# A change to a kernel

A Trainium2 kernel in Tile. Each change is traced through the code before it is run; then its result is given, and at the end why.

## The inputs

From the reference program:

~~~python
kernel_name = 'mk_gnn_resnorm_d1_gnn_r8_2b60a8'
~~~

The reference program's inputs, by name, type and shape:

~~~text
x: float32 [1250, 512]
src: int32 [40000]
dst: int32 [40000]
edge_attr_3: float32 [40000, 3]
edge_weight: float32 [40000]
L0_gnn_W1: float32 [128, 128]
L0_gnn_b1: float32 [128]
L0_gnn_W2: float32 [20, 384]
L0_gnn_b2: float32 [384]
L0_gnn_W3: float32 [128, 384]
L0_gnn_b3: float32 [384]
L0_gnn_U: float32 [128, 128]
L0_gnn_V: float32 [128, 128]
L0_gnn_Wu1: float32 [256, 128]
L0_gnn_bu1: float32 [128]
L0_gnn_Wu2: float32 [128, 384]
L0_gnn_bu2: float32 [384]
~~~

## The kernel

This version passes the check below. Parts that the changes do not touch are left out, as marked.

~~~python
import itertools
import math
from contextlib import ExitStack
import numpy as np
import concourse.bass as bass
import concourse.tile as tile
from concourse import mybir
from concourse._compat import with_exitstack
F32 = mybir.dt.float32
F16 = mybir.dt.float16
BF16 = mybir.dt.bfloat16
F32R = mybir.dt.float32r
# ... lines 13 to 16 left out
PSUM = bass.MemoryType.PSUM
# ... lines 18 to 20 left out
R_CUT = 1.4415
N_RBF = 20
EPS = 1e-05
MAGIC = 12582912.0
TWO_PI = float(np.nextafter(np.float32(2.0 * math.pi), np.float32(0.0)))
NORM = 0.5 * math.sqrt(2.0 / R_CUT)
FEAT = 32
BIAS_ROWS = 65
# ... lines 29 to 31 left out
CPG = 4
SHARE = 16
MARGIN = 8
WIN = SHARE + 2 * MARGIN
GSPAN = CPG * SHARE
REACH = GSPAN - SHARE + WIN
KEPT = P - 2 * MARGIN
LOW = 256
PARTS = 5
# ... lines 41 to 71 left out
):
# ... lines 73 to 80 left out
    sh = Shared()
    sh.x, sh.src, sh.dst, sh.edge_attr, sh.edge_weight, sh.out = (
        x, src, dst, edge_attr, edge_weight, out,
    )
    sh.n_nodes, sh.width, sh.n_edges, sh.NB, sh.tail = n_nodes, width, n_edges, NB, tail
    sh.NCH, sh.NGR, sh.NCP = NCH, NGR, NCP
    const = ctx.enter_context(tc.tile_pool(name="const", bufs=1))
    fields = ctx.enter_context(tc.tile_pool(name="fields", bufs=1))
    sh.counts = fields.tile([P, NB, NGR * GSPAN + REACH - GSPAN], F16, name="counts")
    edges = sh.counts.rearrange("s a n -> s (a n)")[:NCP, : 10 * CHUNK].bitcast(F32)
    sh.att_r, sh.src_r, sh.wgt_r = (
        edges[:, a * CHUNK : (a + n) * CHUNK] for a, n in ((0, 3), (3, 1), (4, 1))
    )
# ... lines 94 to 108 left out
    def numbers(shape, pattern, base, step, name):
# ... lines 110 to 130 left out
    sh.nodes = const.tile([P, NB * width], F32, name="nodes")
    sh.xt = sh.nodes.rearrange("p (b f) -> p b f", f=width)
# ... lines 133 to 144 left out
    sh.more = const.tile([P, 3 * size], F32, name="more")
    sh.rooms = [
        t[:, k * size : (k + 1) * size].rearrange("p (t f) -> p t f", t=CPG)
        for t, n in ((sh.more, 3), (sh.nodes, 2)) for k in range(n)
    ]
# ... lines 150 to 156 left out
    sh.w1_sb = load(nc.sync, w1, [C, C], "w1_sb")
# ... lines 158 to 162 left out
    sh.b1_sb = load(nc.sync, b1.rearrange("(p o) -> p o", o=1), [C, 1], "b1_sb")
# ... lines 164 to 166 left out
    sh.w3_sb = load(nc.sync, w3, [C, V], "w3_sb")
# ... lines 168 to 179 left out
    sh.ones_r = const.tile([BIAS_ROWS, P], BF16, name="ones_r")
# ... lines 181 to 207 left out
    half_n = numbers([P, N_RBF], [[1, N_RBF]], 1, 0, "half_n")
    sh.w2_sb = w2_sb
    sh.b3, sh.bu2 = b3, bu2
    nc.gpsimd.tensor_scalar(half_n, half_n, 0.5, None, op0=ALU.mult)
    sh.sel = const.tile([P, 2, P], F32, name="sel")
    for k in range(2):
        nc.gpsimd.tensor_scalar(sh.sel[:, k, :], lane, place[:, k : k + 1], None, op0=ALU.is_equal)
    sh.number = const.tile([P, 2 * P], F16, name="number")
    nc.gpsimd.iota(
        sh.number, pattern=[[1, 2 * P]], base=0, channel_multiplier=0,
        allow_small_or_imprecise_dtypes=True,
    )
    sh.basis = const.tile([P, TPC * CPG, FEAT], F32, name="basis")
    nc.gpsimd.memset(sh.basis[:, :, N_RBF:], 0.0)
    nc.gpsimd.memset(sh.basis[:, :, N_RBF], 1.0)
    sh.node_x = const.tile([P, width], F32, name="node_x")
    nc.gpsimd.memset(sh.node_x, 0.0)
    nc.gpsimd.memset(sh.att_r[unfilled:, :], 0.0)
    sh.shifts = const.tile([P, 16], F32, name="shifts")
    for k, shift in enumerate((MAGIC, -MAGIC, NORM, -0.5 + 0.5 / LOW, -0.5 + 0.5 / P)):
        nc.gpsimd.memset(sh.shifts[:, k : k + 1], shift)
    sh.ones, sh.ident, sh.lane, sh.part, sh.half_n = ones, ident, lane, part, half_n
    sh.carried = fields.tile([P, NGR, TPC * CPG, CARRY], F32, name="carried")
    sh.attr, sh.local = sh.carried[:, :, :, :3], sh.carried[:, :, :, 3]
    sh.weight = fields.tile([P, NGR, TPC * CPG], F32, name="weight")
    sh.src_i = fields.tile([P, NGR, TPC * CPG], I32, name="src_i")
    sh.src_f = fields.tile([P, NGR, TPC * CPG], F32, name="src_f")
    sh.table1 = tc.dram_tile([NB * P, V + 2 * C], F32, name="table1")
    sh.table2 = tc.dram_tile([NB * P, width], F32, name="table2")
# ... lines 237 to 246 left out
    sh.turn_tiles = turn_tiles
    sh.h_t = const.tile([C, NB * P], F32, name="h_t")
    by_block = sh.h_t.rearrange("c (b p) -> c b p", p=P)
    def turn_s(blocks):
# ... lines 251 to 255 left out
        nc.scalar.copy(s_t[:, :n], tp[:, :n])
        return s_t[:, :n]
    def inner_layer(s_t, blocks):
        step = blocks[1] - blocks[0]
        hp = ps_front.tile([C, 4 * P], F32, name="pp", bufs=4)[:, : len(blocks) * P]
        nc.tensor.matmul(hp, sh.w1_sb, s_t, start=True, stop=True)
        nc.scalar.activation(
            by_block[:, blocks[0] : blocks[-1] + 1 : step, :],
            hp.rearrange("c (b p) -> c b p", p=P), AF.Silu, bias=sh.b1_sb,
        )
    sh.bias = const.tile([BIAS_ROWS, V + 2 * C], BF16, name="bias")
    def part_bias(engine, left, cols):
        engine.tensor_copy(sh.bias[:, cols], left[:BIAS_ROWS])
        engine.tensor_sub(left[:BIAS_ROWS], left[:BIAS_ROWS], sh.bias[:, cols])
        for row in range(32, BIAS_ROWS, 32):
            engine.tensor_copy(sh.bias[row : row + 1, cols], left[row : row + 1])
        low_row = slice(BIAS_ROWS - 1, BIAS_ROWS)
        engine.tensor_sub(sh.bias[low_row, cols], left[low_row], sh.bias[low_row, cols])
    sh.part_bias = part_bias
# ... lines 275 to 279 left out
    def make_rows(blocks):
        for b in blocks:
            pp = ps_front.tile([P, 4 * P], F32, name="pp", bufs=4)[:, :V]
            nc.tensor.matmul(pp, sh.ones_r, sh.bias[:, :V], start=True, stop=False)
            nc.tensor.matmul(pp, by_block[:, b, :], sh.w3_sb, start=False, stop=True)
            table_row(nc, sh, pp, b, places_of_rows[b])
    assert NB == 10
# ... lines 287 to 292 left out
    nc.gpsimd.tensor_scalar(sh.src_r, sh.src_r.bitcast(I32), float(MARGIN), None, op0=ALU.add)
# ... lines 294 to 308 left out
    nc.vector.tensor_scalar(ends[:, 1:2], ends[:, 1:2], float(WIN - 1), None, op0=ALU.is_gt)
# ... lines 310 to 313 left out
    n_first = TPC * CPG
# ... lines 315 to 320 left out
    nc.scalar.copy(
        sh.basis[:, :, N_RBF + 1 : N_RBF + 4].rearrange("p (i j) k -> p k j i", j=CPG),
        by_row[:, : 3 * n_first].rearrange("p (k j i) -> p k j i", k=3, j=CPG),
# ... lines 324 to 335 left out
    tc.add_manual_dep(
        whole.ins, counted.ins.name,
        mybir.DependencyInfo(mybir.DependencyClass.Sync, mybir.DependencyReason.DATA),
        reason="so that the last rows land first",
# ... lines 340 to 347 left out
    for i in range(GROUP):
        nc.sync.dma_start(w2_sb[i * FEAT : i * FEAT + N_RBF, :V], w2)
    nc.sync.dma_start(
        w2_sb.rearrange("(i q) f -> i q f", q=FEAT)[:, N_RBF, :V],
        b2.rearrange("(o f) -> o f", o=1).to_broadcast([GROUP, V]),
    )
    sh.u_sb = load(nc.sync, u, [C, C], "u_sb")
    sh.v_sb = load(nc.sync, v, [C, C], "v_sb")
    sh.wu1_sb = load(nc.sync, wu1.rearrange("(h p) f -> p h f", p=C), [C, 2, C], "wu1_sb")
    sh.bu1_sb = load(nc.sync, bu1.rearrange("(p o) -> p o", o=1), [C, 1], "bu1_sb")
    sh.wu2_sb = load(
        nc.sync, wu2.rearrange("p (h c) -> p h c", c=C)[:, first_last, :], [C, 2, C], "wu2_sb"
    )
# ... lines 361 to 372 left out
def load_nodes(engine, sh, to, first, end, cols, at=0):
# ... lines 374 to 383 left out
def turns(nc, rbf, r, half_n, n):
    ratio = rbf.tile([P, n], F32, name="ratio")
    nc.vector.tensor_scalar(ratio, r, 1.0 / R_CUT, 1.0, op0=ALU.mult, op1=ALU.min)
    turn = rbf.tile([P, n, N_RBF + 1], F32, name="turn")
    nc.vector.tensor_mul(
        turn[:, :, :N_RBF],
        ratio[:, :, None].to_broadcast([P, n, N_RBF]),
        half_n[:, None, :].to_broadcast([P, n, N_RBF]),
    )
    nc.vector.tensor_scalar(turn[:, :, N_RBF], ratio, 0.5, 0.25, op0=ALU.mult, op1=ALU.add)
    whole = rbf.tile([P, n, N_RBF + 1], F32, name="whole")
# ... lines 395 to 397 left out
def waves(nc, rbf, turn, n):
    wave = rbf.tile([P, n, N_RBF + 1], F32, name="wave")
    nc.scalar.activation(wave, turn, AF.Sin, scale=TWO_PI)
    return wave
def damp(nc, rbf, r, wave, basis, n):
    inv = rbf.tile([P, n], F32, name="inv")
    nc.vector.reciprocal(inv, r)
    nc.vector.scalar_tensor_tensor(inv, r, R_CUT, inv, op0=ALU.is_lt, op1=ALU.mult)
    cut = rbf.tile([P, n], F32, name="cut")
    nc.vector.tensor_scalar(cut, wave[:, :, N_RBF], NORM, NORM, op0=ALU.mult, op1=ALU.add)
    nc.vector.tensor_mul(cut, cut, inv)
    nc.vector.tensor_mul(
        basis[:, :, :N_RBF],
        wave[:, :, :N_RBF],
        cut[:, :, None].to_broadcast([P, n, N_RBF]),
    )
def second_table(tc, sh):
# ... lines 415 to 418 left out
    ) as two, tc.tile_pool(name="ps_upd", bufs=1, space=PSUM) as ps_upd:
# ... lines 420 to 425 left out
        for b in range(NB):
# ... lines 427 to 431 left out
            nc.scalar.copy(s_t[:, b, :], tp[:, 3, :])
# ... lines 433 to 440 left out
            nc.scalar.copy(vu[:, b, :], vu_p.rearrange("p i c -> p (i c)"))
# ... lines 442 to 447 left out
            nc.scalar.copy(vv[:, b, :], vv_flat)
# ... lines 449 to 454 left out
        for b in range(NB):
# ... lines 456 to 463 left out
            nc.scalar.activation(h_t, hp, AF.Silu, bias=sh.bu1_sb)
# ... lines 465 to 472 left out
            nc.vector.tensor_mul(
                row[:, :V].rearrange("p (c k) -> p c k", k=3),
                vu[:, b, :].rearrange("p (c k) -> p c k", k=3),
                s13[:, 0, :, None].to_broadcast([P, C, 3]),
# ... lines 477 to 485 left out
def normalize(tc, sh, pool, row, y, low, high, node):
# ... lines 487 to 491 left out
    scale = pool.tile([P, 1], F32, name="scale")
    nc.vector.tensor_scalar(scale, moments[:, 1:2], EPS, None, op0=ALU.add)
    nc.scalar.activation(scale, scale, AF.Sqrt)
    nc.vector.reciprocal(scale, scale)
    nc.vector.tensor_scalar(
        y, row, moments[:, 0:1], scale, op0=ALU.subtract, op1=ALU.mult
# ... lines 498 to 500 left out
def first_table(tc, sh):
# ... lines 502 to 505 left out
    ) as two, tc.tile_pool(name="ps_node", bufs=2, space=PSUM) as ps_node:
        s_t = one.tile([C, NB * P], F32)
        h_t = one.tile([C, NB * P], F32)
        for b0 in range(0, NB, 4):
# ... lines 510 to 517 left out
            nc.scalar.activation(h_t[:, cols], hp[:, : n * P], AF.Silu, bias=sh.b1_sb)
        for b in range(NB):
            pp = ps_node.tile([P, V], F32)
            nc.tensor.matmul(pp, sh.ones_r, sh.bias[:, :V], start=True, stop=False)
            nc.tensor.matmul(pp, h_t[:, b * P : (b + 1) * P], sh.w3_sb, start=False, stop=True)
            table_row(nc, sh, pp, b, two.tile([P, V + 2 * C], F32, name="row"))
def table_row(nc, sh, pp, b, row):
    nc.scalar.copy(row[:, V:], pp[:, C:])
    nc.vector.tensor_mul(
        row[:, :V].rearrange("p (k c) -> p k c", k=3),
        sh.xt[:, b, :V].rearrange("p (c k) -> p k c", k=3),
        pp[:, None, :C].to_broadcast([P, 3, C]),
    )
    nc.sync.dma_start(sh.table1[b * P : (b + 1) * P, :], row)
def windowed(tc, sh):
    nc = tc.nc
    NB, NGR, NCH, width = sh.NB, sh.NGR, sh.NCH, sh.width
    lane, ident = sh.lane, sh.ident
    last_rows = sh.n_edges - (NCH - 1) * CHUNK
    NP = NB * P
# ... lines 538 to 544 stand in the diff
    def lanes(g, i, j):
        c = g * CPG + j
        if c >= NCH:
            return 0
        n = CHUNK if c < NCH - 1 else last_rows
        return max(0, min(P, n - i * P))
    batches = [(g, i) for g in range(NGR) for i in range(TPC) if lanes(g, i, 0)]
    NT = len(batches)
    def tiles(g, i):
        return [j for j in range(CPG) if lanes(g, i, j)]
    def runs(g, i):
        out = []
        for j in tiles(g, i):
            if out and lanes(g, i, out[-1][-1]) == lanes(g, i, j):
                out[-1].append(j)
            else:
                out.append([j])
        return [(slice(js[0], js[-1] + 1), len(js), lanes(g, i, js[0])) for js in out]
    def group_rows(g):
        return max(j + 1 for j in range(CPG) if lanes(g, 0, j)) * WIN
# ... lines 565 to 572 left out
    ) as pool, tc.manual_schedule(), ExitStack() as banks:
        number = sh.number
        turn = pool.tile([P, 2, EPG, N_RBF], F32, name="turn", bufs=1)
# ... lines 576 to 578 left out
        NE = NGR * EPG
        every = sh.weight.rearrange("p g t -> p (g t)")
        inv = pool.tile([P, V], F32, name="vv", bufs=1)[:, :NE]
        ratio = pool.tile([P, NE], F32, name="ratio", bufs=1)
        quarter = pool.tile([P, 1], F32, name="quarter", bufs=1)
        eps = pool.tile([P, 1], F32, name="eps", bufs=1)
        rooted = pool.tile([P, 1], F32, name="rooted", bufs=1)
        fade = pool.tile([P, NE], F32, name="fade", bufs=1)
        src_f = sh.src_f.rearrange("p g t -> p (g t)")
        low = pool.tile([P, NE], F32, name="low", bufs=1)
        worth, less = every, src_f
# ... lines 590 to 600 stand in the diff
            nc.vector.scalar_tensor_tensor(
                inv[:, cols], every[:, cols], R_CUT, inv[:, cols], op0=ALU.is_lt, op1=ALU.mult
            )
            nc.vector.tensor_mul(fade[:, cols], fade[:, cols], inv[:, cols])
        def floors(to, k, size):
            for shift, scale, of in ((k, 1.0 / size, src_f), (0, 1.0, to), (1, 1.0, to)):
                yield nc.scalar.activation(
                    to, of, AF.Identity, bias=sh.shifts[:, shift : shift + 1], scale=scale
                )
        def split_sources():
            nc.vector.scalar_tensor_tensor(worth, part, -2.0, low, op0=ALU.mult, op1=ALU.add)
            nc.vector.scalar_tensor_tensor(
                low, low, float(P), src_f, op0=ALU.mult, op1=ALU.subtract
            )
            nc.scalar.activation(
                less, worth, AF.Identity, bias=-1.0, scale=1.0 - PACK
            )
            nc.scalar.activation(
                worth, worth, AF.Identity, bias=1.0, scale=PACK - 1.0
            )
            nc.vector.scalar_tensor_tensor(
                column, part[:, :, None].to_broadcast([P, NE, 2]), float(WIN),
                sh.local.rearrange("p g t -> p (g t)")[:, :, None].to_broadcast([P, NE, 2]),
                op0=ALU.mult, op1=ALU.add,
            )
        sums = {1: pool.tile([P, width], F32, name="sums_1", bufs=2)}
# ... lines 627 to 633 stand in the diff
            g, i = batches[t]
            rows_t = next(rooms)
            for j in tiles(g, i):
                n = lanes(g, i, j)
                got = nc.gpsimd.indirect_dma_start(
                    out=rows_t[:n, j, :],
                    out_offset=None,
                    in_=sh.table1,
                    in_offset=bass.IndirectOffsetOnAxis(
                        ap=sh.src_i[:n, g, i * CPG + j : i * CPG + j + 1], axis=0
                    ),
                )
                if behind is not None and j == 0:
                    tc.add_manual_dep(
                        got.ins, behind.ins.name, sync,
                        reason="so that rows come while PE is ahead of DVE",
                    )
            clear_rest(t, rows_t, nc.gpsimd)
            rows_of[t] = rows_t
        def make_turns(g, n, part):
            shape = [P, n, EPG, N_RBF]
            args = turn[:, :n].rearrange("p g t n -> p (g t n)")
            if part == 0:
# ... lines 657 to 663 stand in the diff
                    cols = slice(k * N_RBF * EPG, (k + 1) * N_RBF * EPG)
                    at_whole = width + k * N_RBF * EPG
                    whole = sh.h_t[:, at_whole : at_whole + N_RBF * EPG]
                    nc.vector.tensor_scalar(
                        whole, args[:, cols], MAGIC, MAGIC, op0=ALU.add, op1=ALU.subtract
                    )
                    nc.vector.tensor_sub(args[:, cols], args[:, cols], whole)
# ... lines 671 to 683 stand in the diff
            for k in range(0, n, EPG):
                fading[g + k // EPG] = fades_at[:, k : k + EPG]
        def carry(g):
            nc.scalar.copy(basis[:, :, N_RBF + 1 : N_RBF + 1 + CARRY], sh.carried[:, g])
        def carry_places(g):
            nc.scalar.copy(basis[:, :, N_RBF + CARRY], sh.carried[:, g, :, 3])
        def make_basis(g):
            nc.vector.tensor_mul(
                basis[:, :, :N_RBF],
                turn[:, (g + 1) % 2 if g else 0],
                fading.pop(g)[:, :, None].to_broadcast([P, EPG, N_RBF]),
            )
        def turn_basis(g):
            tp = work()
            for i in range(TPC):
                nc.tensor.transpose(
                    tp[:, i * P : (i + 1) * P],
                    basis[:, i * CPG : (i + 1) * CPG, :].rearrange("p t f -> p (t f)"), ident,
                )
            turned[g] = pool.tile([P, TPC, P], F32, name="basis_t", bufs=2)
            nc.scalar.copy(turned[g].rearrange("p i e -> p (i e)"), tp)
        def clear_rest(t, tile, engine=nc.vector):
# ... lines 706 to 710 left out
        def make_hot(t):
            g, i = batches[t]
            hots[t] = pool.tile([P, CPG, WIN], F32, name="hot", bufs=2)
            clear_rest(t, hots[t])
            for js, n, m in runs(g, i):
                e = i * CPG + js.start
                shape = [m, n, WIN]
                nc.vector.tensor_tensor(
                    hots[t][:m, js, :],
                    lane[:m, None, :WIN].to_broadcast(shape),
                    factors_of(t, js)[:m, :, V + 3 : V + 4].to_broadcast(shape),
                    op=ALU.is_equal,
                )
        def make_spread(t):
            g, i = batches[t]
            spread[t] = pool.tile([P, CPG, 3, WIN], F32, name="spread", bufs=2)
            clear_rest(t, spread[t])
            for js, n, m in runs(g, i):
                e = i * CPG + js.start
                shape = [m, n, 3, WIN]
                nc.vector.tensor_mul(
                    spread[t][:m, js],
                    hots[t][:m, js, None, :].to_broadcast(shape),
                    factors_of(t, js)[:m, :, V : V + 3, None].to_broadcast(shape),
                )
        def distances(t):
            g, i = batches[t]
            onehots[t] = pool.tile([P, CPG, P], F16, name="one", bufs=3)
            for j in tiles(g, i):
                e = g * EPG + i * CPG + j
                nc.scalar.activation(
                    onehots[t][:, j, :], number[:, :P], AF.Abs, bias=low[:, e : e + 1]
                )
        def mark_sources(t):
            g, i = batches[t]
            for j in tiles(g, i):
                e = g * EPG + i * CPG + j
                one = onehots[t][:, j, :]
                nc.scalar.activation(
                    one, one, AF.Relu, scale=less[:, e : e + 1], bias=worth[:, e : e + 1]
# ... lines 751 to 753 left out
        def new_banks(name, sizes):
            factor_banks.close()
            banks.push(factor_banks)
            of = factor_banks.enter_context(tc.tile_pool(name=name, bufs=1, space=PSUM))
            return [
                of.tile([P, n, BANK], F32, name=f"{name}_{k}") for k, n in enumerate(sizes)
            ]
        def factors_of(t, js):
            return made_in[t][:, js]
        def edge_factors(t):
            g, i = batches[t]
            for j in tiles(g, i):
                rows = slice(j * FEAT, j * FEAT + N_RBF + 1 + CARRY)
                made = nc.tensor.matmul(
# ... lines 768 to 778 stand in the diff
            msg = rows_of.pop(t)
            make_hot(t)
            for js, n, m in runs(g, i):
                nc.vector.tensor_mul(msg[:m, js, V:], msg[:m, js, V:], factors_of(t, js)[:m, :, C:V])
            make_spread(t)
            for js, n, m in runs(g, i):
                nc.vector.tensor_mul(
                    msg[:m, js, :V].rearrange("p t (k c) -> p t k c", k=3),
                    msg[:m, js, :V].rearrange("p t (k c) -> p t k c", k=3),
# ... lines 788 to 794 stand in the diff
            pair = pool.tile([P, CPG, PARTS * WIN], F16, name="pair", bufs=2)
# ... lines 796 to 810 stand in the diff
            if i == 0:
                aggs[g] = ps_sum.tile([P, width], F32, name="agg")
            agg, msg, js = aggs[g], msgs.pop(t), tiles(g, i)
            for j in js:
                nc.tensor.matmul(
                    agg[j * WIN : (j + 1) * WIN, :], hots[t][:, j, :],
                    msg[:, j, :width], start=(i == 0), stop=False, skip_group_check=True,
                )
            for c in range(3):
                for j in js:
                    nc.tensor.matmul(
                        agg[j * WIN : (j + 1) * WIN, c * C : (c + 1) * C],
# ... lines 823 to 826 left out
        def count_links(t):
            g, i = batches[t]
            if i == 0:
                adjs[g] = all_links
            adj, one, pair, js = adjs[g], onehots.pop(t), pairs.pop(t), tiles(g, i)
            to = adj[:, : PARTS * REACH].rearrange("s (p n) -> s p n", n=REACH)
            if i == 0 and g:
                nc.tensor.matmul(
                    to[:, :, : REACH - GSPAN], ident, passed.pop(g),
                    start=True, stop=False, skip_group_check=True,
                )
            for j in js:
                m = lanes(g, i, j)
                at = j * SHARE
                nc.tensor.matmul(
                    to[:, :, at : at + WIN], one[:m, j, :],
                    pair[:m, j, :].rearrange("e (p n) -> e p n", n=WIN),
# ... lines 844 to 846 left out
        def close_group(g):
            agg, rows = aggs.pop(g), group_rows(g)
            if g % 2 == 0:
                assert rows == P
                sums[g] = pool.tile([P, width], F32, name="sums_0", bufs=1)
                nc.scalar.copy(sums[g], agg)
            else:
                own = min(rows, KEPT)
                nc.scalar.copy(sums[g][:own, :], agg[:own, :])
            if g < NGR - 1:
                close_links(g)
            if g % 2 and g + 2 < NGR:
                assert rows == P
                sums[g + 2] = pool.tile([P, width], F32, name="sums_1", bufs=2)
                nc.scalar.copy(sums[g + 2][P - WIN :, :], agg[P - WIN :, :])
        def clear_unused(g):
            rows = group_rows(g)
            if rows < KEPT:
                assert rows == P - WIN
                nc.vector.memset(sums[g][rows:KEPT, :], 0.0)
        def close_links(g):
            adj = links(g)
            if g + 1 < NGR:
                passed[g + 1] = pool.tile([P, PARTS, REACH - GSPAN], F32, name="passed", bufs=1)
                nc.scalar.copy(passed[g + 1], adj[:, :, GSPAN:])
            high = pool.tile([P, PARTS, GSPAN], F32, name="high", bufs=1)
            nc.scalar.activation(
                high, adj[:, :, :GSPAN], AF.Identity, scale=1.0 / PACK, bias=sh.shifts[:, 0:1]
            )
            nc.scalar.activation(kept(g, 1), high, AF.Identity, bias=sh.shifts[:, 1:2])
        def kept(g, h):
            return by_group[:, h, :, g * GSPAN : (g + 1) * GSPAN]
        def low_counts(g):
            nc.vector.scalar_tensor_tensor(
                kept(g, 0), kept(g, 1), -PACK, links(g)[:, :, :GSPAN], op0=ALU.mult, op1=ALU.add
            )
            del adjs[g]
        passed = {}
        def reach(g):
            return tiles(g, 0)[-1] * SHARE + WIN
        def links(g):
            return adjs[g][:, : PARTS * REACH].rearrange("s (p n) -> s p n", n=REACH)[:, :, : reach(g)]
        x1s = {}
        blks = {}
        def sum_block(b, k):
            if k == 0:
                blks[b] = (
                    work() if b < NB - 1 else ps_sum.tile([P, BANK], F32, name="begun")
                )
            nc.tensor.matmul(
                blks[b], sh.sel[:, k, :], sums.pop(2 * b + k), start=(k == 0), stop=(k == 1)
# ... lines 898 to 912 left out
        def after_factors(got):
            tc.add_manual_dep(
                got.ins, made.ins.name, sync, reason="so that transfers spread over the batches"
# ... lines 916 to 921 left out
        def take_block(b):
            blk, xb = blks.pop(b), node_x
# ... lines 924 to 938 left out
        def turn_nodes(b):
# ... lines 940 to 945 left out
            nc.scalar.copy(x_t.rearrange("p i n -> p (i n)"), tp)
            upd[b] = [x_t]
        def times_u(b):
            x_t = upd[b][0]
            vu_p = work() if b < NB - 1 else ps_sum.tile([P, BANK], F32, name="adj")
# ... lines 951 to 955 left out
            nc.scalar.copy(vu, vu_p[:, :V])
            upd[b].insert(1, vu)
        def times_uv(b):
            x_t = upd[b][0]
            vv_p = work() if b < NB - 1 else ps_sum.tile([P, BANK], F32, name="begun")
# ... lines 961 to 967 left out
            if b < NB - 1:
                vv = pool.tile([P, V], F32, name="vv", bufs=1)
                nc.scalar.copy(vv, vv_p[:, :V])
# ... lines 971 to 976 left out
        def add_parts(b):
            flat = upd[b].pop()
# ... lines 979 to 982 left out
            upd[b].append(total)
        def lengths(b):
            square = upd[b].pop()
# ... lines 986 to 990 left out
            upd[b].append(tp)
        def ready_root():
            nc.scalar.activation(rooted, quarter, AF.Sqrt)
        def ready_curve():
            nc.scalar.activation(rooted, quarter, AF.Silu)
        def root(b):
            tp = upd[b].pop()
            n_t = pool.tile([C, P], F32, name="n_t", bufs=1)
            nc.scalar.activation(n_t, tp[:, :P], AF.Sqrt)
            upd[b].append(n_t)
# ... lines 1001 to 1006 left out
        def curve(b):
            hp = upd[b][0]
            h_t = pool.tile([C, P], F32, name="h_t", bufs=1)
            nc.scalar.activation(h_t, hp[:, :P], AF.Silu, bias=sh.bu1_sb)
            upd[b] = upd[b][1:] + [h_t]
        def layer(out, h_t, h, stop):
            bias = sh.bias[:, V + h * C : V + (h + 1) * C]
            nc.tensor.matmul(out, sh.ones_r, bias, start=True, stop=False)
            nc.tensor.matmul(out, h_t, sh.wu2_sb[:, h, :], start=False, stop=stop)
        def factors(b):
            vu, vv, h_t = upd[b]
            sp = work()
            if b == NB - 1:
                nc.tensor.matmul(sp[:, : 2 * C], sh.ones_r, sh.bias[:, V:], start=True, stop=False)
# ... lines 1021 to 1027 left out
            upd[b].append(sp)
            if b < NB - 2:
                keep_scale(b)
        def keep_scale(b):
            sp = upd[b].pop()
            s1 = pool.tile([P, C], F32, name="s1", bufs=1)
            nc.scalar.copy(s1, sp[:, :C])
            upd[b].append(s1)
# ... lines 1036 to 1041 left out
        def scale_row(b):
            vu, vv, h_t, s1 = upd[b]
            row = x1s[b][:, :V]
            nc.vector.tensor_mul(
                row.rearrange("p (c k) -> p c k", k=3),
                vu.rearrange("p (c k) -> p c k", k=3),
                s1[:, :, None].to_broadcast([P, C, 3]),
# ... lines 1049 to 1069 left out
        def end_row(b):
            h_t, prod = upd.pop(b)
            s = x1s[b][:, V:]
            if b == NB - 1:
# ... lines 1074 to 1076 left out
                ended.append(
# ... lines 1078 to 1086 left out
            nc.scalar.copy(x1s[b][:, V:], sp[:, :C])
# ... lines 1088 to 1128 left out
        def behind_rows(made):
            if ended:
                tc.add_manual_dep(
                    made.ins, ended[0].ins.name, sync,
                    reason="so that DVE ends the last rows with no other engine at its ports",
# ... lines 1134 to 1158 left out
        def begin_out(chain, a):
            b, begin, end = chain
            if a == begin:
                accs[b] = ps_sum.tile([P, BANK], F32, name="begun")
# ... lines 1163 to 1165 left out
        def copy_begun(b, chain=None):
            to = pool.tile([P, width], F32, name="begun", bufs=1)
            nc.scalar.copy(to, accs.pop(b))
# ... lines 1169 to 1175 left out
        def join_rest(chain):
            to = rest.pop(chain[0])
# ... lines 1178 to 1187 left out
        def end_out(b, by_vector):
            row = rest.pop(b)
            nc.vector.tensor_add(row, row, accs.pop(b))
# ... lines 1191 to 1194 left out
            scale = pool.tile([P, 2], F32, name="scale")
            nc.scalar.activation(scale[:, 0:1], moments[:, 1:2], AF.Sqrt, bias=eps)
            if not by_vector:
                nc.scalar.activation(scale[:, 1:2], moments[:, 0:1], AF.Identity, scale=-1.0)
            ending[b] = row, scale, moments[:, 0:1]
        def norm_out(b, queues=()):
            row, scale, mean = ending.pop(b)
            nc.vector.reciprocal(scale[:, 0:1], scale[:, 0:1])
            if not queues:
                nc.scalar.activation(scale[:, 1:2], scale[:, 1:2], AF.Identity, scale=scale[:, 0:1])
                nc.scalar.activation(
                    row, row, AF.Identity, scale=scale[:, 0:1], bias=scale[:, 1:2]
# ... lines 1207 to 1209 left out
            for k, queue in enumerate(queues):
                cols = slice(k * width // n, (k + 1) * width // n)
                nc.vector.tensor_scalar(
                    row[:, cols], row[:, cols], mean, scale[:, 0:1],
                    op0=ALU.subtract, op1=ALU.mult,
# ... lines 1215 to 1227 left out
        def at(when, step, rank, fn, *args):
            when.setdefault(step, []).append((rank, fn, args))
# ... lines 1230 to 1260 left out
        for b in range(NB):
            begin = last_step[2 * b + 1] + 1
            begins.append(begin)
            if b < NB - 1:
                assert begin == 8 * b + 8
                at(late, begin, 1, sum_block, b, 0)
                at(first, begin + 1, 1, sum_block, b, 1)
                links_at = (
# ... lines 1269 to 1271 left out
                    (late, 7, 1, factors), (dve, 8, 1, scale_row), (dve, 9, 3, dot_row),
                )
                last = (early, 10, 6)
                if b == NB - 2:
                    links_at = (
# ... lines 1277 to 1279 left out
                        (first, 8, 5, factors), (first, 8, 6, keep_scale), (first, 8, 7, scale_row),
# ... lines 1281 to 1285 left out
            else:
                at(early, begin, 0.1, sum_block, b, 0)
                at(early, begin, 0.35, sum_block, b, 1)
                links_at = (
# ... lines 1290 to 1292 left out
                    (early, 5, 1, factors), (dve, 6, 1, scale_row),
# ... lines 1294 to 1333 left out
        assert len(row_order) == 10
# ... lines 1335 to 1341 left out
        after = 0
        free_slots = [(8 * c + step, when) for c in range(3, NB) for step, when in slots]
        for chain, a in units:
            ready = max(ends[a] + 2, last_step[2 * chain[0] + 1] + 3, after)
            while free_slots[0][0] < ready:
                free_slots.pop(0)
            step, when = free_slots.pop(0)
            if a == chain[1]:
                block = (a, chain[2], chain[0], 1)
                at(dve, step - 1, 9, cast_counts, nc.scalar.copy, "cast", CASTS, NB - 1, [block])
            at(when, step, 8, begin_out, chain, a)
            after = step
            if a == chain[2] - 1:
                after = step + 1
                if chain[0] >= KEPT_APART:
                    join = after + (after % 8 == 1)
                    assert 4 <= join - last_step[2 * chain[0] + 1] <= 11
# ... lines 1359 to 1361 left out
        assert after < NT - 5
        at(
            dve, NT - 7, 9, cast_counts, nc.scalar.copy, "cast", CASTS, NB - 1,
# ... lines 1365 to 1385 left out
        assert sorted(units) == [(b, a) for b in ahead_of_last for a in range(begun[b], old)]
        spare = (
# ... lines 1388 to 1391 left out
        for when, step, n in spare:
            for b, a in itertools.islice(left, n):
                at(when, NT + step, 7, add_out, b, a, a + 1)
        assert next(left, None) is None
        copy = nc.gpsimd.tensor_copy
        at(
            dve, NT + 1, 9, cast_counts, copy, "cast_last", 1, NB + 2,
# ... lines 1399 to 1403 left out
        ):
            blocks = [(begun.get(b, 0), old, b, 1) for b in bs]
            by = nc.scalar.copy if bs == (6, 4) else copy
# ... lines 1407 to 1411 left out
        def turn_u():
# ... lines 1413 to 1415 left out
            nc.scalar.copy(ut, tp[:, :C])
            upd["ut"] = ut
        def make_uv():
            tp = work()
            nc.tensor.matmul(tp[:, :C], upd.pop("ut"), sh.v_sb, start=True, stop=True)
            nc.scalar.copy(uv_sb, tp[:, :C])
# ... lines 1422 to 1431 left out
        for k in range(3):
            make_turns(0, 1, k)
        fades(slice(0, EPG))
        make_turns(0, 1, 3)
        make_basis(0)
        for _ in by_low:
            pass
        next(by_half)
        ps_work = banks.enter_context(tc.tile_pool(name="ps_work", bufs=1, space=PSUM))
# ... lines 1441 to 1449 stand in the diff
        made = edge_factors(0)
        for k in range(3):
            to = (
                ps_sum.tile([P, BANK], F32, name=("agg", "begun")[k]) if k < 2 else work()
            )
            turn_attr(k, to.rearrange("p (i e) -> p i e", i=TPC))
        fades(slice(EPG, NE))
        split_sources()
        all_links = ps_sum.tile([P, BANK], F32, name="adj")
        fades_at = spare_columns(all_links)
        bring_fades(1)
        for g in range(1 + FADES, NGR, FADES):
# ... lines 1462 to 1464 left out
        at(dve, 6, 9, nc.vector.memset, sums[1][P - WIN :, :], 0.0)
        three = node_x.rearrange("(r q) f -> r q f", q=32)[:3, 0, :]
        for h in range(2):
            nc.sync.dma_start(
                three[:, h * C : (h + 1) * C],
                sh.bu2.rearrange("(h o c) -> h o c", o=1, c=C)[2 * h].to_broadcast([3, C]),
            )
        at(dve, 4, 9, sh.part_bias, nc.vector, node_x[:, : 2 * C], slice(V, V + 2 * C))
        at(dve, 4, 9.1, nc.vector.memset, node_x[:MARGIN, : 2 * C], 0.0)
        ahead = 3
        for t in range(ahead - 1):
            gather(t)
        gather(ahead - 1, made)
        behind = set(amid) - {last + 1 for last in last_step.values()}
# ... lines 1479 to 1484 stand in the diff
                made_in[NT - 1] = made_in[NT - 3]
            if t == NT - 1:
                out_banks.update(zip(in_factors, new_banks("out", [1] * CPG), strict=True))
            run(first, t)
            if 1 <= t <= NT:
# ... lines 1490 to 1495 stand in the diff
            if t + 1 in (NT - 3, NT - 2):
                edge_factors(t + 2)
            if t + ahead < NT:
                gather(t + ahead, made if t + ahead < NT - 2 else None)
            if t in behind:
                count_links(t - 1)
            run(mid, t)
            run(late, t)
# ... lines 1504 to 1530 left out
def _general(ctx, tc, sh):
# ... lines 1532 to 1543 left out
    NT = NG * GROUP
    edges = ctx.enter_context(tc.tile_pool(name="edges", bufs=1))
    sh.bu2_sb = edges.tile([P, 2, C], F32, name="bu2_sb")
# ... lines 1547 to 1564 left out
    assert EJ <= sh.NGR * TPC * CPG
    weight_e = sh.weight.rearrange("p g t -> p (g t)")[:EP, :EJ]
    nc.sync.dma_start(weight_e, sh.edge_weight.rearrange("(p j) -> p j", p=EP))
    before = edges.tile([P, P], F32)
    diff = sort_pool.tile([P, P], I32)
    nc.gpsimd.iota(diff, pattern=[[1, P]], base=0, channel_multiplier=-1)
    nc.vector.tensor_scalar(before, diff, 0.0, None, op0=ALU.is_gt)
# ... lines 1572 to 1597 left out
    assert EJ <= width
    mine = sh.nodes[:EP, : NB * EJ].rearrange("p (b j) -> p b j", b=NB)
    upto = sort_pool.tile([EP, NB, EJ], F32)
    for b in range(NB):
        nc.vector.tensor_scalar(mine[:, b, :], blk_i, float(b), None, op0=ALU.is_equal)
        nc.vector.tensor_tensor_scan(
            upto[:, b, :], ones[:EP, :EJ], mine[:, b, :], 0.0, op0=ALU.mult, op1=ALU.add
# ... lines 1605 to 1610 left out
    with tc.tile_pool(name="ps_sort", bufs=1, space=PSUM) as ps_sort:
# ... lines 1612 to 1622 left out
        nc.vector.tensor_tensor_scan(end, ones[:, :NB], groups, 0.0, op0=ALU.mult, op1=ALU.add)
        nc.vector.tensor_sub(start, end, groups)
        nc.vector.tensor_scalar(
            first, start[:EP, :], float(GROUP * P), -1.0, op0=ALU.mult, op1=ALU.add
        )
        nc.vector.tensor_add(first, first, rows_before)
    for b in range(NB):
        nc.vector.scalar_tensor_tensor(
            upto[:, b, :], upto[:, b, :], first[:, b : b + 1], mine[:, b, :],
            op0=ALU.add, op1=ALU.mult,
# ... lines 1633 to 1642 left out
    nc.vector.scalar_tensor_tensor(row_i, lane_i, float(NT), tile_i, op0=ALU.mult, op1=ALU.add)
    scatters = []
    for j in range(EJ):
# ... lines 1646 to 1651 left out
        tc.declare_no_dep(st.ins, group="scatters", reason="each edge has a slot of its own")
        tc.add_to_no_dep_group("scatters", st.ins)
        scatters.append(st)
    keep = edges.tile([P, NG], F32)
    nc.vector.tensor_scalar(keep, group_no, start[:, 0:1], None, op0=ALU.not_equal)
    for b in range(1, NB):
        nc.vector.scalar_tensor_tensor(
            keep, group_no, start[:, b : b + 1], keep, op0=ALU.not_equal, op1=ALU.mult
        )
    last_f = edges.tile([P, NB], F32)
    nc.vector.tensor_scalar(last_f, end, -1.0, float(P), op0=ALU.add, op1=ALU.mult)
    last_i = edges.tile([P, NB], I32)
    nc.vector.tensor_scalar(last_i, last_f, sh.part, None, op0=ALU.add)
# ... lines 1665 to 1667 left out
    for st in scatters:
        tc.add_manual_dep(got.ins, st.ins.name, sync, reason="it reads all edges' records")
# ... lines 1670 to 1672 left out
    nc.gpsimd.memset(basis[:, :, N_RBF:], 0.0)
    nc.gpsimd.memset(basis[:, :, N_RBF], 1.0)
    NQ = 8
    TQ = NT // NQ
    with tc.tile_pool(name="rbf", bufs=2) as rbf:
        for q in range(NQ):
            ts = slice(q * TQ, (q + 1) * TQ)
            wave = waves(nc, rbf, turns(nc, rbf, slots[:, ts, 3], sh.half_n, TQ), TQ)
            damp(nc, rbf, slots[:, ts, 3], wave, basis[:, ts, :], TQ)
    def edge_sums(table, sums, begin, finish, add, pool, ps_agg):
        wide = table.shape[1]
        hots, aggs = {}, {}
        running = [zeros]
        def close_group(g):
            total_g = pool.tile([P, width], F32, name="total_g", bufs=4)
            nc.vector.scalar_tensor_tensor(
                total_g, running[0], keep[:, g : g + 1], aggs.pop(g), op0=ALU.mult, op1=ALU.add
# ... lines 1690 to 1692 left out
        for step in range(NT + LAG):
# ... lines 1694 to 1706 left out
            if t >= 0:
                g, i = divmod(t, GROUP)
                if i == 0:
                    aggs[g] = ps_agg.tile([P, width], F32, name="agg")
                nc.tensor.matmul(
                    aggs[g], hots.pop(t), finish(t), start=(i == 0), stop=(i == GROUP - 1)
# ... lines 1713 to 1727 left out
    ) as ps_agg, tc.tile_pool(name="ps_eb", bufs=4, space=PSUM) as ps_eb, tc.tile_pool(
        name="ps_bt", bufs=2, space=PSUM
    ) as ps_bt, tc.manual_schedule():
        basis_t, ebs, msgs = {}, {}, {}
        def turn_basis(g):
# ... lines 1733 to 1737 left out
            nc.scalar.copy(basis_t[g], tp)
        def edge_factors(t):
# ... lines 1740 to 1742 left out
            ebs[t] = ps_eb.tile([P, V], F32, name="eb")
            rows = slice(i * FEAT, i * FEAT + N_RBF + 1)
# ... lines 1745 to 1747 left out
        def begin1(t, rows_t):
            if t + LEAD < NT:
                edge_factors(t + LEAD)
            eb = ebs.pop(t)
            msg = pool.tile([P, V + 2 * C], F32, name="msg")
            nc.vector.tensor_mul(msg[:, V:], rows_t[:, V:], eb[:, C:])
            along = pool.tile([P, V], F32, name="along")
            for k in range(3):
                nc.scalar.activation(
                    along[:, k * C : (k + 1) * C], msg[:, V + C :], AF.Copy,
                    scale=slots[:, t, k : k + 1],
                )
            nc.vector.tensor_mul(
                by_component(msg[:, :V]),
                by_component(rows_t[:, :V]),
                eb[:, None, :C].to_broadcast([P, 3, C]),
            )
            msgs[t] = msg, along
        def finish1(t):
            msg, along = msgs.pop(t)
# ... lines 1768 to 1812 left out
    for i, (shape, dtype) in enumerate(_OUTS):
# ... lines 1814 to 1822 left out
~~~

## The check

Each version is built for the chip and then run in the instruction-level simulator with its race detector on. The run must end, and the outputs must be finite and agree with the reference within bounds. A version can fail by a data race, a semaphore race, a deadlock, NaN or inf, wrong values, a read of memory that it has not written, or a refusal by the build. The simulator fills memory that was never written with NaN and refuses most reads of bytes that still belong to an earlier tile. Tile gives a tile its slot at its first write; tiles of one tag take their slots in the order in which the code first writes them, while other ready work may be reordered; a deadlock over slots is found when the kernel is built. The race detector takes semaphore waits and drains, with what follows from them, as order. Queue order serves between TensorE's matmuls and transposes, except in the row-tile case below; on another engine it does not order a compute instruction's write after an earlier compute instruction's read, whatever the distance. It also counts as data races, when nothing orders them, two engines on one PSUM bank and 32-partition quadrant, reads included; two matmuls from different row tiles of one tiling mode into one bank and quadrant; and two Pool instructions in which different Q7 cores both read or both write the same 16 partitions, the cores being counted from each operand's start partition. A wait on an engine's compute instruction covers its earlier compute instructions. Most reads of SBUF or PSUM bytes last written under another tensor's name are refused, padding included.

## Change 1, to the kernel above

~~~diff
--- before.py
+++ after.py
@@ -538,7 +538,7 @@
     BANK = 512
     EPG = TPC * CPG
     CASTS = 2
-    FADES = 4
+    FADES = 2
     assert NP == PARTS * LOW and P == 2 * GSPAN and WIN == 2 * SHARE and NGR == 2 * NB
     assert NB * width == 2 * CPG * (V + 2 * C)
     assert LOW == 2 * P and PARTS * REACH <= BANK and sh.n_nodes + MARGIN <= NP
@@ -590,11 +590,11 @@
         column = pool.tile([P, NE, 2], F16, name="column", bufs=1)
         part = pool.tile([P, V], F32, name="square", bufs=1)[:, :NE]
         def ratios():
-            nc.vector.tensor_scalar(ratio, every, 1.0 / R_CUT, 1.0, op0=ALU.mult, op1=ALU.min)
+            nc.vector.tensor_scalar(ratio, every, 0.5 / R_CUT, 0.5, op0=ALU.mult, op1=ALU.min)
             nc.vector.memset(quarter, 0.25 * TWO_PI)
             nc.vector.memset(eps, EPS)
         def cosines():
-            nc.scalar.activation(fade, ratio, AF.Sin, bias=quarter, scale=-0.5 * TWO_PI)
+            nc.scalar.activation(fade, ratio, AF.Sin, bias=quarter, scale=-TWO_PI)
             nc.scalar.activation(fade, fade, AF.Identity, bias=sh.shifts[:, 2:3], scale=NORM)
         def fades(cols):
             nc.vector.reciprocal(inv[:, cols], every[:, cols])
@@ -627,7 +627,7 @@
         def work():
             return ps_work.tile([P, BANK], F32, name="work")
         rows_of, msgs, onehots, turned, hots, spread = {}, {}, {}, {}, {}, {}
-        aggs, adjs, pairs, with_numbers = {}, {}, {}, {}
+        aggs, adjs, pairs = {}, {}, {}
         sync = mybir.DependencyInfo(mybir.DependencyClass.Sync, mybir.DependencyReason.DATA)
         rooms = itertools.cycle(sh.rooms)
         def gather(t, behind=None):
@@ -657,7 +657,7 @@
                 share = ratio[:, g * EPG : (g + n) * EPG].rearrange("p (g t) -> p g t", t=EPG)
                 nc.vector.tensor_mul(
                     turn[:, :n], share[:, :, :, None].to_broadcast(shape),
-                    halves[-1][:, None, None, :].to_broadcast(shape),
+                    numbers[-1][:, None, None, 1 : N_RBF + 1].to_broadcast(shape),
                 )
             elif part in (1, 2):
                 for k in range(part - 1, min(part, n)):
@@ -671,13 +671,14 @@
             elif part == 3:
                 nc.scalar.activation(args, args, AF.Sin, scale=TWO_PI)
         basis = sh.basis
-        halves, fading = [sh.half_n], {0: fade[:, :EPG]}
+        numbers, fading = [number], {0: fade[:, :EPG]}
         def spare_columns(links):
             spare = links[:, PARTS * REACH :]
-            assert N_RBF + FADES * EPG <= BANK - PARTS * REACH
-            nc.scalar.copy(spare[:, :N_RBF], sh.half_n)
-            halves.append(spare[:, :N_RBF])
-            return spare[:, N_RBF : N_RBF + FADES * EPG]
+            words = PARTS * WIN // 2
+            assert words + FADES * EPG <= BANK - PARTS * REACH
+            nc.scalar.copy(spare[:, :words], number[:, : 2 * words].bitcast(F32))
+            numbers.append(spare[:, :words].bitcast(F16))
+            return spare[:, words : words + FADES * EPG]
         def bring_fades(g):
             n = min(FADES, NGR - g) * EPG
             nc.scalar.copy(fades_at[:, :n], fade[:, g * EPG : g * EPG + n])
@@ -768,11 +769,6 @@
                     made_in[t][:, j, : V + CARRY], turned[g][rows, i, :], sh.w2_sb[rows, :],
                     start=True, stop=True,
                 )
-                if t - 1 in with_numbers and j == CPG - 1:
-                    tc.declare_no_dep(
-                        made.ins, with_numbers.pop(t - 1).ins,
-                        reason="factors lie in other columns than the numbers",
-                    )
             return made
         def messages(t):
             g, i = batches[t]
@@ -788,7 +784,6 @@
                     factors_of(t, js)[:m, :, None, :C].to_broadcast([m, n, 3, C]),
                 )
             run(amid, t)
-            make_pair(t)
             msgs[t] = msg
         def make_pair(t):
             g, i = batches[t]
@@ -796,15 +791,12 @@
             for js, n, m in runs(g, i):
                 e = g * EPG + i * CPG + js.start
                 shape = [m, n, PARTS * WIN // 2, 2]
-                numbers = number[:, : PARTS * WIN] if t >= NT - 3 else numbers_at
-                made_pair = nc.vector.tensor_tensor(
+                nc.vector.tensor_tensor(
                     pair[:m, js, :].rearrange("p t (l h) -> p t l h", h=2),
-                    numbers[:m].rearrange("p (l h) -> p l h", h=2)[:, None].to_broadcast(shape),
+                    numbers[-1][:m].rearrange("p (l h) -> p l h", h=2)[:, None].to_broadcast(shape),
                     column[:m, e : e + n, None, :].to_broadcast(shape),
                     op=ALU.is_equal,
                 )
-                if t < NT - 3:
-                    with_numbers[t] = made_pair
             pairs[t] = pair
         def add_messages(t):
             g, i = batches[t]
@@ -1441,9 +1433,6 @@
         ps_sum = banks.enter_context(tc.tile_pool(name="ps_sum", bufs=1, space=PSUM))
         [eb] = new_banks("eb", [CPG])
         made_in.update({t: eb for t in range(NT - 3)})
-        spare = eb[:, CPG - 1, BANK - PARTS * WIN // 2 :]
-        nc.scalar.copy(spare, number[:, : PARTS * WIN].bitcast(F32))
-        numbers_at = spare.bitcast(F16)
         turn_basis(0)
         for _ in by_half:
             pass
@@ -1479,6 +1468,8 @@
         for t in range(max(*first, *early, *late, *dve, *mid) + 1):
             if t < NT:
                 messages(t)
+            if t < NT and t in behind:
+                make_pair(t)
             if t == NT - 4:
                 assert all(len(tiles(*batches[u])) == CPG // 2 for u in range(NT - 3, NT))
                 made_in[NT - 3], made_in[NT - 2] = new_banks("halves", [CPG // 2] * 2)
@@ -1490,6 +1481,8 @@
                 add_messages(t - 1)
                 if t not in behind:
                     count_links(t - 1)
+            if t < NT and t not in behind:
+                make_pair(t)
             run(early, t)
             if t + 1 < NT - 2:
                 made = edge_factors(t + 1)
~~~

### Trace

1. Hunks in order.
- H1: `FADES` 4 to 2; sizes `fades_at` and the `bring_fades` period.
- H2: `ratio` is halved; the `cosines` scale doubles.
- H3: `with_numbers` is removed.
- H4: `make_turns` part 0 multiplies by `numbers[-1][..., 1 : N_RBF + 1]` (F16) in place of `halves[-1]`.
- H5: `numbers = [number]`; `spare_columns` copies 80 words of `number` into the spare columns of `all_links` (PSUM, tag "adj") and appends an F16 view.
- H6: the `declare_no_dep` in `edge_factors` is removed.
- H7: `make_pair` leaves `messages`.
- H8: `make_pair` always reads `numbers[-1][:m]`.
- H9: the copy of numbers into `eb[:, CPG - 1, ...]` is removed.
- H10, H11: `make_pair(t)` is called in the main loop, early for `t in behind`, after `count_links(t - 1)` otherwise.

2. Constants. P = 128, WIN = 32, GSPAN = 64, REACH = 64 - 16 + 32 = 80, PARTS * REACH = 400, so `spare` has 112 columns. NB = 10, NGR = 20. `turn_basis` fills a 512-column bank with TPC blocks of 128 and copies the whole of `tp`, so TPC = 4 and EPG = 16. The old assert agrees: 20 + 4 * 16 = 84 <= 112. The new one: words = 160 // 2 = 80, and 80 + 2 * 16 = 112 <= 112. Numbers occupy columns 400 to 479, fades 480 to 511, the last word of the bank. It fits exactly.

3. H2 with H4: is the arithmetic the same? Old turn: min(r / R, 1) * n / 2, with `half_n` = 0.5 * (1..20). New: min(0.5 r / R, 0.5) * n. `sh.number` is an iota with `base=0`, so elements 1 to 20 hold 1 to 20, exact in F16. Halving is exact in fp32, so the products match. In `cosines`, -0.5 * TWO_PI * ratio_old equals -TWO_PI * ratio_new. The printed readers of `ratio` in `windowed` are these two; lines 1422 to 1431 are left out. `turns` in the general path has its own `ratio` and still uses `half_n`.

4. H4: is the operand legal? First group: `make_turns(0, 1, 0)` runs before `spare_columns`, so `numbers[-1]` is `number` in SBUF, offset one F16 element, 2 bytes, both inputs from partition 0. Later groups read the F16 view in PSUM at byte 1600 + 2 = 1602. The Trainium skill, "PSUM — Partial Sum Buffer", states that VectorE reads any dtype at a multiple of its element size, a 2-byte-aligned bf16 read included, and takes at most one tensor input from PSUM. `share` is in SBUF, so there is one. The same page warns that PSUM writes must be 4 bytes wide; the H5 copy is `bitcast(F32)` on both sides, the form of the removed H9 line. Packed pairs such as (0, 1) = 0x3C000000 are normal fp32 values, so the copy keeps the bits.

5. H5: do the matmuls of `count_links` damage the numbers? They write `to = adj[:, : PARTS * REACH]`, columns 0 to 399. `start=True` clears written-bits over the bank, not data, and VectorE reads of columns 400 to 511 see the ScalarE copy unchanged. The copy is made under the name `all_links` before the main loop, so the first `make_pair(0)` finds written bytes.

6. H1: are fades there in time? `bring_fades(1)` writes groups 1 and 2; the loop gives g = 3, 5, ..., 19; at g = 19, n = min(2, 1) * 16 = 16. Every group from 1 to 19 gets an entry in `fading`. The step at which `bring_fades(g)` is scheduled stands in lines 1462 to 1464, which are left out. The loop is written in terms of `FADES`, and each refill follows group g - 1 in the same buffer as it did at period 4.

7. H8: does the shape of the new operand match? `shape = [m, n, PARTS * WIN // 2, 2]` = [m, n, 80, 2]. The old operand was either `number[:, : PARTS * WIN]` or `numbers_at`, both 160 wide. The new line has no column slice, so the width is that of `numbers[-1]`. `make_pair` runs only in the main loop, after `fades_at = spare_columns(all_links)`, so `numbers[-1]` is `spare[:, :80].bitcast(F16)`, 160 wide, which rearranges to [m, 80, 2]. The 256-wide `number` would not match, but it is no longer last in the list. The assignment to `numbers` inside `make_pair` is gone, so the name resolves to the list. `column` is SBUF; one PSUM input.

8. H10, H11: slots and order of `pair`, `bufs=2`. Trip 0: `make_pair(0)`, no count. Trip t not behind: `count_links(t - 1)` pops pair t - 1, then `make_pair(t)`. Trip t behind: `make_pair(t)` with pair t - 1 live, two slots, then `count_links(t - 1)` late. Pair t - 2 was consumed in trip t - 1 either way. Trip NT: `count_links(NT - 1)` finds the pair from trip NT - 1. At most two tiles are live, so no slot cycle forms. `column` is written by `split_sources()` before the loop. VectorE order changes only in that `run(first, t)` work precedes the pair.

9. New bank sharing: VectorE now reads bank "adj" every batch while TensorE accumulates there and ScalarE runs `close_links` and `bring_fades` there. The check counts two engines on one bank and quadrant as a race unless ordered. All accesses go through the one tile `all_links`, and Tile serializes same-bank pairs of two engines within a tensor. Trip t not behind: count(t - 1), pair(t) waits, count(t) waits on pair(t) by data too. Trip behind: pair(t), then count(t - 1) waits. Every edge points backward in program order, so no cycle arises. No printed line declares an exemption on this bank. A read between accumulating matmuls is synchronised, which the same skill page allows, and it touches other columns.

10. H6, H9: which waits go? The removed `declare_no_dep` took an order away; removing it cannot open a race, and bank 3 of `eb` no longer holds numbers. The `eb` tile's first write is now the `edge_factors(0)` matmul, and `factors_of` reads only columns below V + CARRY. `messages(t)` still reads `eb`, so `edge_factors(t + 1)` stays ordered after it. No printed use of `numbers_at`, `halves` or `with_numbers` remains.

11. Lifetime of tag "adj": can `times_u` take the slot while pairs are still made? `vu_p = work() if b < NB - 1 else ps_sum.tile([P, BANK], F32, name="adj")` applies to b = 9 only, with `begin = last_step[19] + 1` = NT. The last pair is made in trip NT - 1, and `count_links(NT - 1)` uses `all_links` later still. The last three batches formerly read SBUF because `eb` closes at NT - 4; `ps_sum` stays open, so the PSUM view is valid to the end.

12. Weighing. Values are unchanged (step 3), the bank is filled exactly (step 2), shapes and slots hold (steps 7, 8). The riskiest new access is the VectorE read of `numbers[-1]` in the accumulating bank; `numbers.append(spare[:, :words].bitcast(F16))` makes it a view of `all_links`, which keeps it under Tile's ordering. The unseen schedule of `bring_fades` is the remaining doubt. The version is expected to pass.

Verdict before the run: it passes the check (chance of passing: 80 in 100).

### Result

The version passed the check. It also gave the right result on a Trainium2 chip.

## Why change 1 passed

A near version failed with a data race:

~~~text
PsumBankConflict: PSUM bank conflict (core 0): PE WRITE(eb_0_396) and the earlier DVE READ(eb_0_396) both use PSUM bank 7, partitions 0-31, and nothing orders them: the earlier instruction is DVE instruction #59 and engine PE is only synchronized with DVE instructions through #58.
Prior Instruction I-494 : DVE TensorTensor out=[dt.float16@pair_493_set:[[640, 128], [1, 640]]] in=[dt.float16@eb_0_396_set+3936:[[4096, 128], [0, 4], [1, 160]], dt.float16@column_365_set:[[640, 128], [2, 4], [0, 80], [1, 2]]] op=AluOpType.is_equal  update:S[DVE_49]++1
[cut]
~~~

From that version to this one (the hunks that bear on the fault; 7 others are left out):

~~~diff
--- before.py
+++ after.py
@@ -672,11 +672,12 @@
                 nc.scalar.activation(args, args, AF.Sin, scale=TWO_PI)
         basis = sh.basis
-        halves, fading = [sh.half_n], {0: fade[:, :EPG]}
+        numbers, fading = [number], {0: fade[:, :EPG]}
         def spare_columns(links):
             spare = links[:, PARTS * REACH :]
-            assert N_RBF + FADES * EPG <= BANK - PARTS * REACH
-            nc.scalar.copy(spare[:, :N_RBF], sh.half_n)
-            halves.append(spare[:, :N_RBF])
-            return spare[:, N_RBF : N_RBF + FADES * EPG]
+            words = PARTS * WIN // 2
+            assert words + FADES * EPG <= BANK - PARTS * REACH
+            nc.scalar.copy(spare[:, :words], number[:, : 2 * words].bitcast(F32))
+            numbers.append(spare[:, :words].bitcast(F16))
+            return spare[:, words : words + FADES * EPG]
         def bring_fades(g):
             n = min(FADES, NGR - g) * EPG
@@ -769,9 +770,4 @@
                     start=True, stop=True,
                 )
-                if t - 1 in with_numbers:
-                    tc.declare_no_dep(
-                        made.ins, with_numbers[t - 1].ins,
-                        reason="factors lie in other columns than the numbers",
-                    )
             return made
         def messages(t):
@@ -797,13 +792,10 @@
                 e = g * EPG + i * CPG + js.start
                 shape = [m, n, PARTS * WIN // 2, 2]
-                numbers = number[:, : PARTS * WIN] if t >= NT - 3 else numbers_at
-                made_pair = nc.vector.tensor_tensor(
+                nc.vector.tensor_tensor(
                     pair[:m, js, :].rearrange("p t (l h) -> p t l h", h=2),
-                    numbers[:m].rearrange("p (l h) -> p l h", h=2)[:, None].to_broadcast(shape),
+                    numbers[-1][:m].rearrange("p (l h) -> p l h", h=2)[:, None].to_broadcast(shape),
                     column[:m, e : e + n, None, :].to_broadcast(shape),
                     op=ALU.is_equal,
                 )
-                if t < NT - 3:
-                    with_numbers[t] = made_pair
             pairs[t] = pair
         def add_messages(t):
@@ -1442,7 +1434,4 @@
         [eb] = new_banks("eb", [CPG])
         made_in.update({t: eb for t in range(NT - 3)})
-        spare = eb[:, CPG - 1, BANK - PARTS * WIN // 2 :]
-        nc.scalar.copy(spare, number[:, : PARTS * WIN].bitcast(F32))
-        numbers_at = spare.bitcast(F16)
         turn_basis(0)
         for _ in by_half:
~~~

The riskiest access is VectorE's read of F16 numbers from a PSUM bank that TensorE also writes. The rule comes from the Trainium skill, "PSUM — Partial Sum Buffer": two engines on one bank and quadrant collide even at different columns. The message agrees.

In the near version `make_pair` read `numbers_at` inside `eb`. I-494 reads `eb_0_396_set+3936`, which is fp32 word 1968 = 3 × 512 + 432, the last 80 words of `eb[:, CPG - 1]`. `tc.declare_no_dep(made.ins, with_numbers[t - 1].ins, ...)` exempted every matmul of `edge_factors` from that read, on the ground of "other columns". PE was therefore synchronized with DVE through #58 only, and the read was #59. The message is cut, but it puts the write in the bank of the read, and of the `edge_factors` matmuls only the one with `j == CPG - 1` writes that bank.

The original kernel exempted only `j == CPG - 1`. Since it passed, some other wait of TensorE must still have covered the read, perhaps one at the three earlier matmuls with queue order covering the fourth; those three write other banks, and the printed lines do not show which wait it was.

This version takes the numbers out of `eb` and drops the exemption. `numbers.append(spare[:, :words].bitcast(F16))` makes them a view of `all_links`, columns 400 to 479. No printed line exempts that tile, so Tile orders the read against the `count_links` matmuls. This version was also right on the chip; no chip run of the near version is shown.

The trace in hindsight. Steps 9 and 10 decided it: the read goes through `all_links` with no exemption, and removing `declare_no_dep` only restores order.

Step 4 is false in "the H5 copy is `bitcast(F32)` on both sides": only the source `number[:, : 2 * words]` is bitcast; `spare[:, :words]` is already F32, so the write is still 4 bytes wide.

Step 6 rested on the left-out schedule of `bring_fades`. Step 11 inferred `last_step[19] + 1` = NT from a left-out definition, step 2 inferred TPC = 4, and step 3 left unseen readers of `ratio` open. The pass and the right chip result settle these doubts for the inputs run.

To carry over. When constants are kept in spare columns of a PSUM bank that matmuls write, check that every read of them stays ordered against those matmuls by bank and quadrant. A `declare_no_dep` argued from disjoint columns, between two engines on one PSUM bank and quadrant, is safe only if another wait still orders the pair.
